# A change to a kernel

A Trainium2 kernel in raw Bass. Each change is traced through the code before it is run; then its result is given, and at the end why.

## The inputs

From the reference program:

~~~python
kernel_name = 'mk_prb_d1_jaxref_r8_3d8673'
~~~

The reference program's inputs, by name, type and shape:

~~~text
L0_attn_x: float32 [2, 1024, 256]
L0_attn_qkv_w: float32 [16, 48]
L0_attn_conv_w0: float32 [8, 1, 3, 3]
L0_attn_conv_b0: float32 [8]
L0_attn_conv_w1: float32 [8, 1, 3, 3]
L0_attn_conv_b1: float32 [8]
L0_attn_proj_w: float32 [16, 16]
L0_attn_proj_b: float32 [16]
L0_attn_ln_w: float32 [16]
L0_attn_ln_b: float32 [16]
L0_ffn_gate_weight: float32 [16, 256]
L0_ffn_e_score_correction_bias: float32 [16]
L0_ffn_gate_proj: float32 [16, 176, 256]
L0_ffn_up_proj: float32 [16, 176, 256]
L0_ffn_down_proj: float32 [16, 256, 176]
L0_ffn_shared_gate_w: float32 [352, 256]
L0_ffn_shared_up_w: float32 [352, 256]
L0_ffn_shared_down_w: float32 [256, 352]
~~~

## The kernel

This version passes the check below. Parts that the changes do not touch are left out, as marked.

~~~python
from contextlib import ExitStack
import concourse.bass as bass
from concourse import mybir
F32 = mybir.dt.float32
F32R = mybir.dt.float32r
I32 = mybir.dt.int32
ALU = mybir.AluOpType
ACT = mybir.ActivationFunctionType
AX = mybir.AxisListType
P = 128
B = 2
ROWS = 1024
H = 256
KT = H // P
T = B * ROWS
C = 16
TOK = H // C
# ... lines 18 to 20 left out
TOP = 6
# ... lines 22 to 24 left out
NBLK = 4
BT = T // NBLK
TILES = BT // P
SHARED = -(-SI // P)
UNITS = SHARED * NBLK
# ... lines 30 to 33 left out
NT = T * TOP // P + NE - 1
RT = NT + 1
KEEP = 8
REC = KT * 2 * I + 2 * H
XW = H + NE
RING = 7
LEAD = 4
LANES = 6
FLIGHT_AHEAD, FLIGHT = 2, 3
PACED = 40
YRING = 4
# ... lines 45 to 47 left out
MARKS = (5, 9, 12, 14, 15, 16)
PARTS = 7
READY = {0: MARKS[0] * TOP, MARKS[0] * TOP - NE + 1: MARKS[1] * TOP, MARKS[1] * TOP - NE + 1: TOK * TOP}
DONE = {first: min(mark * TOP + NE - 1, NT) for first, mark in zip((0,) + MARKS[1:], MARKS[1:])}
# ... lines 52 to 68 left out
XCHUNKS = ((0, 4), (4, 10), (10, 16))
# ... lines 70 to 75 left out
XN_OUT_AT = 32
FULL = T * TOP // P
PADS_AT = 2
PROJECTIONS_AT = {91 + j: (j,) for j in range(8)}
PROJECTION_WEIGHTS_AT = range(85, 89)
NORM_AT = 100
GROUPS = ((0, 3), (3, 6), (6, 9), (9, 12), (12, 14), (14, 15), (15, 16))
# ... lines 83 to 93 stand in the diff
    return sum(last - first for first, last, _ in (FETCHES[m] for m in range(n + 1) if place_of(m) == place_of(n)))
def quota_until(t):
    return min(sum(WINDOW_OPS) - AHEAD, 7 * min(t, SENT_BY) // 4 + (19 * max(t - SENT_BY, 0) + 9) // 10)
def attention_quota(t):
    return quota_until(t + 1) - quota_until(t)
def late_jobs(s):
    if s not in range(5):
# ... lines 101 to 109 left out
class Tally:
    def __init__(self):
        self.n = 0
    def add(self, k=1):
        self.n += k
    def value(self):
        return self.n
def build(nc, x, wall, wexp, consts, out):
    ctx = ExitStack()
    with ctx:
        cursor = [16512]
        def at(name, shape, dt=F32, offset=None):
            size = 4
            for n in shape[1:]:
                size *= n
            if offset is None:
                offset = cursor[0]
                cursor[0] += -(-size // 32) * 32
            return nc.alloc_sbuf_tensor_at(name, shape, dt, offset=offset)
        def sem(name):
# ... lines 130 to 136 stand in the diff
        upto_c = at("upto_c", [P, NE, TOK], F32R, prod_at + 1792 * 4)
        sc = at("sc", [P, HD * P])
        cst = at("cst", [P, CONSTS])
        ident = at("ident", [P, P])
        mask8 = at("mask8", [P, WIN])
        stats = at("stats", [P, TOK, 6])
        mv = at("mv", [P, TOK, 2])
        rstd = at("rstd", [P, TOK])
        expo = at("expo", [P, 8])
        idle = at("idle", [P, 1])
        gw = at("gw", [P, KT, 2 * NE], F32R)
        lane_f = at("lane_f", [P, 1])
        slot_i = at("slot_i", [P, KEEP * TOK], I32)
# ... lines 150 to 155 stand in the diff
        spare = at("spare", [P, WIDE * H], F32, blk_at)
        assert cursor[0] == blk_at + 4 * WIDE * H
        q_at = cursor[0]
        qkv = at("qkv", [P, 2 * B * COMBO])
        after_q, cursor[0] = cursor[0], q_at + 2 * COMBO * 4
        raw_at = cursor[0]
        raw = at("raw", [P, SHARED, WTILE])
# ... lines 163 to 165 left out
        zrow = at("zrow", [P, XW])
        assert cursor[0] <= after_q, cursor[0] - after_q
        cursor[0] = after_q
        xrow = at("xrow", [P, C * XW])
# ... lines 170 to 173 left out
        xg = at("xg", [P, RING, XW])
        assert cursor[0] <= t_at + T * 4
        cursor[0] = t_at + T * 4
        y_s = at("y_s", [P, YRING, H])
# ... lines 178 to 187 left out
        gat = at("gat", [P, FEW - 1, WIDE * H])
# ... lines 189 to 193 left out
        sil_at = cursor[0]
        sil = at("sil", [P, SILS, BT])
        in_lo = at("in_lo", [P, SILS, BT], F32R, sil_at)
        lt = at("lt", [2 * NE, LTS, 2 * P], F32, sil_at)
        both = at("both", [2 * NE, NE])
        tri = at("tri", [P, P], F32R)
        all1 = at("all1", [P, P], F32R)
# ... lines 201 to 206 stand in the diff
        guA = [ctx.enter_context(nc.psum_tensor(f"gate{i}", [P, BT], F32)) for i in range(2)]
        guB = [ctx.enter_context(nc.psum_tensor(f"up{i}", [P, BT], F32)) for i in range(2)]
        ps_y = ctx.enter_context(nc.psum_tensor("ps_y", [P, TILES * H], F32))
        misc = [ctx.enter_context(nc.psum_tensor(f"misc{i}", [P, 512], F32)) for i in range(2)]
        x_in = [sem(f"x_in{i}") for i in range(len(XCHUNKS))]
        cst_in, xn_out = sem("cst_in"), sem("xn_out")
        tail_zeros, pads_ok, pad_zeros = sem("tail_zeros"), sem("pads_ok"), sem("pad_zeros")
        xn_in, out_sp, out_act, w_in, tail_in = sem("xn_in"), sem("out_sp"), sem("out_act"), sem("w_in"), sem("tail_in")
        raw_in = [sem(f"raw_in{i}") for i in range(SHARED)]
        sent = [sem(f"sent{i}") for i in range(LANES)]
# ... lines 217 to 223 stand in the diff
        lt_ps, lt_sb, both_ok, logit_ps, sig_ok = sem("lt_ps"), sem("lt_sb"), sem("both_ok"), sem("logit_ps"), sem("sig_ok")
        qkv_ps, qkv_ok, qkv_odd = sem("qkv_ps"), sem("qkv_ok"), sem("qkv_odd")
        tables, tri_ok, sel_ok, prefix_ps, ediag_ok, erow_ps, rows_ok = (
            sem("tables"), sem("tri_ok"), sem("sel_ok"), sem("prefix_ps"), sem("ediag_ok"), sem("erow_ps"), sem("rows_ok"))
        slots_ok, weights_ok, norm_ok = sem("slots_ok"), sem("weights_ok"), sem("norm_ok")
        wsplit_hi, wsplit_lo = sem("wsplit_hi"), sem("wsplit_lo")
        g_ps, u_ps, sil_ok, m_ok, ihi_ok, ilo_ok, ilo_dve = (
            sem("g_ps"), sem("u_ps"), sem("sil_ok"), sem("m_ok"), sem("ihi_ok"), sem("ilo_ok"), sem("ilo_dve"))
        d_ok, y_ok = sem("d_ok"), sem("y_ok")
        first_ps, second_ps, xt_sb, gate_ok, mid_ok, it_sb, y_sb = (
            sem("first_ps"), sem("second_ps"), sem("xt_sb"), sem("gate_ok"), sem("mid_ok"), sem("it_sb"), sem("y_sb"))
        step, sub_ok, exp_ok, att_ok, attx_ok = sem("step"), sem("sub_ok"), sem("exp_ok"), sem("att_ok"), sem("attx_ok")
        at_ps, at_sb, z_ps, z_sb, sq_ok = sem("at_ps"), sem("at_sb"), sem("z_ps"), sem("z_sb"), sem("sq_ok")
        var_ok, dev_ok = sem("var_ok"), sem("dev_ok")
        row = cst[:, C_ROW:CONSTS]
        begins = sc[:, 0:5 * (PARTS + 1) * NE].rearrange("p (n e) -> p n e", n=5)
        seg = sc[:, HD * P - TOK * NE:]
        begins_left = sc[:, 5 * (PARTS + 1) * NE:HD * P - TOK * NE]
        xw = xrow[:, :].rearrange("p (c w) -> p c w", w=XW)
# ... lines 243 to 245 left out
        SC, VAL, PAIR, GS, GR, BEAT, EIGHT, SUM, ONE, TWO = 0, 256, 512, 896, 960, 1024, 1280, 1408, 1536, 1792
        MORE, SAME, COUNT = 512, 768, 1024
        prodf = prod[:, :, :].rearrange("p a b -> p (a b)")
        def area(a, n):
            return prodf[:, a:a + n]
        def ce(a):
            return area(a, 256).rearrange("p (c e) -> p c e", e=NE)
# ... lines 253 to 256 left out
        places = [gat[:, i, :] for i in range(FEW - 1)] + [spare[:, :], sc[:, 0:WIDE * H]] + [prod[:, i, H:H + WIDE * H] for i in range(2)]
        def bank(n):
            return (misc[1][:, :], ps_y[:, 0:2 * H], ps_y[:, 2 * H:4 * H])[n % 3]
        def normed(engine, n):
            both = sum(m in SHARED_NORMS for m in range(n + 1))
            engine.wait_ge(xn_ok, 2 * (n + 1) - both)
            if n in SHARED_NORMS:
                engine.wait_ge(xn_odd, both)
        def lt_bank(n):
            return (guA[0], guA[1], guB[0], guB[1])[n % LTS][0:2 * NE, 0:2 * P]
        def job_bank(n):
            if FIRST_JOBS <= n < EARLY_JOBS:
                return misc[1][:, :]
            if n < FIRST_JOBS:
                return (misc[1][:, :], ps_y[:, 0:2 * H], ps_y[:, 2 * H:4 * H])[n % 3]
            return (misc[1][:, :], misc[0][:, :], ps_y[:, 0:2 * H], ps_y[:, 2 * H:4 * H])[n % 4]
# ... lines 273 to 280 left out
        def landed(engine, lanes, n):
            for i, lane in enumerate(lanes):
                if len(range(i, n, LANES)):
                    engine.wait_ge(lane, 16 * len(range(i, n, LANES)))
        def zero_tiles(engine, t0, t1, done):
            engine.dma_start(xs_dram[t0 * P:t1 * P, :].rearrange("(t p) w -> p t w", p=P),
                             zrow[:, :].unsqueeze(1).to_broadcast([P, t1 - t0, XW])).then_inc(done, 16)
        def zero_pads(engine, queue, quads):
            engine.wait_ge(pads_ok, 1)
            engine.wait_ge(tail_zeros, 16)
            regs = [engine.alloc_register(f"pad_at{quads[0]}_{i}") for i in range(4)]
            for e in quads:
                queue.load(regs, pad_row[0:1, e:e + 4])
                for reg in regs:
                    row0 = queue.snap(reg, min_val=0, max_val=NT * P)
                    engine.dma_start(xs_dram[bass.ds(row0, P), :], zrow[:, :]).then_inc(pad_zeros, 16)
        def zeros_left(engine):
            engine.wait_ge(tail_zeros, 16)
            engine.wait_ge(pad_zeros, 16 * NE)
        def load_x(engine, n, b_of):
            c0, c1 = XCHUNKS[n]
            for run, b, r in lane_runs():
                if b == b_of:
                    engine.dma_start(yacc[run, c0 * H:c1 * H].rearrange("p (c w) -> p c w", w=H),
                                     x[b].rearrange("(c r) w -> r c w", c=C)[r, c0:c1, :]).then_inc(x_in[n], 16)
# ... lines 306 to 312 stand in the diff
                                     yacc[run, c0 * H:c1 * H].rearrange("p (c w) -> p c w", w=H)).then_inc(done, 16)
        block = ctx.enter_context(nc.Block())
        @block.sync
        def _(sp):
            for n in range(len(XCHUNKS)):
                load_x(sp, n, 0)
                if n == 1:
                    sp.dma_start(cst[:, :], consts).then_inc(cst_in, 16)
            for m in range(SHARED):
                sp.dma_start(raw[:, m, :], wall[m]).then_inc(raw_in[m], 16)
            sp.wait_ge(zeros, 1)
            zero_tiles(sp, FULL, NT + 1, tail_zeros)
            for e in range(TAIL):
                sp.dma_start(wrec[:, e * REC:(e + 1) * REC], wexp[:, e * REC:(e + 1) * REC]).then_inc(w_in, 16)
            zero_pads(sp, nc.sync, range(0, NE // 2, 4))
            sp.wait_ge(d_ok, UNITS)
# ... lines 329 to 334 stand in the diff
            def load_tile(t):
                if t in READY:
                    landed(sp, sent, READY[t])
                if t >= RING:
                    sp.wait_ge(mid_ok, t - RING + 1)
# ... lines 340 to 346 stand in the diff
                if t + LEAD < NT:
                    load_tile(t + LEAD)
                if t >= 3:
                    store_tile(t - 3)
                if t - XN_OUT_AT in range(2 * 4):
                    run, b, r = lane_runs()[t - XN_OUT_AT]
                    sp.dma_start(by_lane(xn_dram, b, r), xw[run, :, 0:H]).then_inc(xn_out, 16)
                if XN_AT <= t < XN_AT + 2 * 4:
                    sp.wait_ge(attx_ok, 16)
                    sp.wait_ge(xn_out, 16 * 8)
                    run, b, r = lane_runs()[t - XN_AT]
                    sp.dma_start(xn2[run, :], xn_dram[ROWS * b:ROWS * (b + 1), :].rearrange("(k m) w -> k (m w)", m=TOK)[r]
                                 ).then_inc(xn_in, 16)
            for i in range(len(OUT_CHUNKS)):
                store_out(sp, i, 0, out_sp)
            sp.wait_ge(out_sp, 16 * 4 * len(OUT_CHUNKS))
            for i in range(YRING):
                sp.wait_ge(put[i], 16 * len(range(i, NT, YRING)))
        @block.gpsimd
        def _(pool):
            nc.gpsimd.memset(ident[:, :], 0.0).then_inc(gen, 1)
            nc.gpsimd.memset(mask8[:, :], 1.0).then_inc(gen, 1)
            nc.gpsimd.memset(expo[:, :], -0.5).then_inc(gen, 1)
            nc.gpsimd.memset(zrow[:, :], 0.0).then_inc(zeros, 1)
            pool.wait_ge(gen, 3)
            nc.gpsimd.affine_select(out=ident[:, :], in_=ident[:, :], compare_op=ALU.not_equal, fill=1.0, base=0,
# ... lines 373 to 378 left out
            def power(q):
                c0, c1 = XCHUNKS[q]
                pool.wait_ge(stat, q + 1)
                nc.gpsimd.tensor_tensor(rstd[:, c0:c1], mv[:, c0:c1, 1], expo[:, 0:c1 - c0], ALU.pow).then_inc(rstd_ok, 1)
                pool.wait_ge(rstd_ok, q + 1)
                nc.gpsimd.tensor_tensor(mv[:, c0:c1, 0], mv[:, c0:c1, 0], rstd[:, c0:c1], ALU.mult).then_inc(shift_ok, 1)
# ... lines 385 to 414 left out
            for n in range(TOK * TOP):
                c, k = divmod(n, TOP)
                if n % (4 * TOP) == 0:
                    pool.wait_ge(slots_ok, c // 4 + 1)
                landed_one = n - (FLIGHT_AHEAD if n < PACED else FLIGHT)
                if landed_one >= 0:
                    pool.wait_ge(sent[landed_one % LANES], 16 * (landed_one // LANES + 1))
                if (n - PACED) * 3 // 5 > 0:
                    pool.wait_ge(mid_ok, (n - PACED) * 3 // 5)
                o = c * KEEP + k
                nc.gpsimd.indirect_dma_start(xs_dram[0:DONE[max(d for d in DONE if d <= c)] * P, :],
                                             bass.IndirectOffsetOnAxis(slot_i[:, o:o + 1], 0), xw[:, c, :], None
                                             ).then_inc(sent[n % LANES], 16)
# ... lines 428 to 445 stand in the diff
                act.wait_ge(raw_in[m], 16)
                nc.scalar.activation(w_hi[:, m, :], raw[:, m, :], ACT.Copy).then_inc(wsplit_hi, 1)
            def norm(n):
                act.wait_ge(shift_ok, [q for q in range(len(XCHUNKS)) if XCHUNKS[q][0] <= 2 * n][-1] + 1)
                for c in (2 * n,) if n in SHARED_NORMS else (2 * n, 2 * n + 1):
                    nc.scalar.activation(xw[:, c, 0:H], yacc[:, c * H:(c + 1) * H], ACT.Identity, bias=mv[:, c, 0:1],
# ... lines 452 to 501 left out
            nc.scalar.activation(area(SC, 256), misc[0][:, 0:TOK * NE], ACT.Sigmoid).then_inc(sig_ok, 1)
            for u in range(UNITS):
                first, second, last = late_jobs(u - 2)
                silu(u)
                for n in range(FIRST_JOBS) if u == 1 else first:
# ... lines 507 to 516 left out
            act.wait_ge(rows_ok, 2)
# ... lines 518 to 535 left out
            def result(t):
                if t + 2 in EXP_AT and t:
                    act.wait_ge(y_sb, t)
                act.wait_ge(second_ps, rounds(t, 3))
                if t >= YRING:
                    act.wait_ge(put[t % YRING], 16 * (t // YRING))
                elif t == 0:
                    act.wait_ge(qkv_ps, QKV_JOBS)
                nc.scalar.activation(y_s[:, t % YRING, :], ps_y[:, t % 2 * 2 * H:t % 2 * 2 * H + H], ACT.Copy).then_inc(y_sb, 1)
            def late_step(t):
                for b, piece in ATTX_AT.get(t, ()):
                    bt, br = divmod(b, 2)
                    if (b, piece) == (0, 0):
                        act.wait_ge(xn_out, 16 * 8)
                        landed(act, sent, TOK * TOP)
# ... lines 551 to 559 left out
                for j in TRANSPOSES_AT.get(t, ()):
                    bt, i = divmod(j, WIN)
                    act.wait_ge(at_ps, j + 1)
                    for l in range(2):
                        src = misc[j % 2][:, 0:2 * P].rearrange("p (h c a l) -> p l h c a", h=2, a=4, l=2)[:, l]
# ... lines 565 to 571 left out
                for j in PROJECTIONS_AT.get(t, ()):
                    act.wait_ge(z_ps, j + 1)
                    nc.scalar.activation(xrow[:, j * 512:(j + 1) * 512], misc[j % 2][:, :], ACT.Square).then_inc(sq_ok, 1)
# ... lines 575 to 578 left out
            for t in range(NT + 3):
                if t < NT:
                    gate(t)
                if 2 <= t < NT + 2 and t - 1 not in EXP_AT:
# ... lines 583 to 585 left out
                else:
                    if t >= 3:
                        result(t - 3)
                    if t + 2 < NT:
# ... lines 590 to 595 left out
        def _(pe):
            pe.wait_ge(masks, 1)
            for _ in range(WARM_UP):
                nc.tensor.matmul(guA[0][:, 0:P], ident[:, :], ident[:, :], start=True, stop=True)
            def transposes(n):
# ... lines 601 to 603 left out
                for i in range(2):
                    for k in range(KT):
                        o = (i * KT + k) * P
                        last = nc.tensor.transpose(bank(n)[:, o:o + P], xw[:, 2 * n + i, k * P:(k + 1) * P], ident[:, :])
# ... lines 608 to 618 left out
            def logits_back(n):
# ... lines 620 to 622 left out
                for i in range(2):
                    c = 2 * n + i
                    last = nc.tensor.matmul(misc[0][:, c * NE:(c + 1) * NE], lt[:, n % LTS, i * P:(i + 1) * P], both[:, :],
                                            start=True, stop=True, skip_group_check=True)
                last.then_inc(logit_ps, 1)
            def qkv_job(n):
                bt, i, jh = job(n)
                if n == 0:
                    pe.wait_ge(blk_ok, 1)
                    pe.wait_ge(lo_ok, VISITS)
                if n < FIRST_JOBS:
                    before = n - 3
                elif n < EARLY_JOBS:
                    before = n - 1 if n > FIRST_JOBS else FIRST_JOBS - 3
                else:
# ... lines 638 to 643 stand in the diff
                    if on_vector(before):
                        pe.wait_ge(qkv_odd, (before - EARLY_JOBS) // 4 + 1)
                    else:
                        pe.wait_ge(qkv_ok, before + 1 - max(before + 1 - EARLY_JOBS, 0) // 4)
                for q, (xs, ws) in enumerate(((xT_hi, blk_hi), (xT_lo, blk_hi), (xT_hi, blk_lo))):
                    last = nc.tensor.matmul(job_bank(n)[:, 0:3 * C * WIN], xs[:, jh, 2 * i + bt:T:16], ws[:, :], start=(q == 0), stop=(q == 2))
                last.then_inc(qkv_ps, 1)
            def prefix():
                pe.wait_ge(tri_ok, 1)
                wide = TOK * NE
                pe.wait_ge(sel_ok, 1)
                nc.tensor.matmul(misc[0][:, 0:wide], tri[:, :], selm[:, :], start=True, stop=False, skip_group_check=True)
                pe.wait_ge(sel_ok, 2)
                nc.tensor.matmul(misc[0][:, NE:wide].rearrange("p (c e) -> p c e", e=NE), all1[:, :],
                                 upto_c[:, :, 0:TOK - 1].rearrange("p e c -> p c e"), start=False, stop=True, skip_group_check=True)
                for n, mark in enumerate(MARKS):
                    last = nc.tensor.matmul(misc[0][:, wide + n * NE:wide + (n + 1) * NE], all1[:, :], upto_c[:, :, mark - 1],
                                            start=True, stop=True, skip_group_check=True)
                last.then_inc(prefix_ps, 1)
            def expert_rows():
# ... lines 664 to 669 stand in the diff
                    pe.wait_ge(m_ok, u - 1)
                else:
                    pe.wait_ge(lt_sb, VISITS)
                pe.wait_ge(lo_ok, VISITS if b else 2)
                pe.wait_ge(wsplit_lo, tile + 1)
                for a, (ps, done) in enumerate(((guA[u % 2], g_ps), (guB[u % 2], u_ps))):
                    for k in range(KT):
# ... lines 677 to 683 left out
            def down(u):
                tile, b = u % SHARED, u // SHARED
                first, final = tile == 0, tile == SHARED - 1
                if first and b:
                    pe.wait_ge(y_ok, b)
# ... lines 689 to 695 left out
                for t in range(TILES):
                    for q, (xs, ws) in enumerate(((in_hi[:, u % 2, :], w_hi), (in_hi[:, u % 2, :], w_lo), (in_lo[:, u % SILS, :], w_hi))):
                        last = nc.tensor.matmul(ps_y[:, t * H:(t + 1) * H], xs[:, t * P:(t + 1) * P],
                                                ws[:, tile, UP:WTILE], start=(first and q == 0 and t % 2 == 0),
                                                stop=(final and q == 2), skip_group_check=True)
                last.then_inc(d_ok, 1)
            for n in range(VISITS):
                transposes(n)
                if n == 1:
                    for _ in range(KEEP_WARM):
                        nc.tensor.matmul(guB[1][:, 0:P], ident[:, :], ident[:, :], start=True, stop=True)
# ... lines 707 to 719 left out
            prefix()
            for s in range(UNITS):
                if s + 2 < UNITS:
                    gate_up(s + 2, s)
                down(s)
                for n in late_jobs(s)[2]:
# ... lines 726 to 731 stand in the diff
                    pe.wait_ge(xt_sb, t - 1)
                for k in range(KT):
                    last = nc.tensor.transpose(guB[t % 2][:, k * P:(k + 1) * P], xg[:, t % RING, k * P:(k + 1) * P], ident[:, :])
                return last
            def gate_up_tile(t, record):
                pe.wait_ge(xt_sb, t + 1)
# ... lines 738 to 743 left out
            def middle(t):
                pe.wait_ge(mid_ok, t + 1)
                if t >= 2:
                    pe.wait_ge(y_sb, t - 1)
                elif t == 0:
                    pe.wait_ge(qkv_ok, QKV_JOBS - EARLY_JOBS // 4)
                    pe.wait_ge(qkv_odd, EARLY_JOBS // 4)
                for k in range(2):
                    o = t % 2 * 2 * H + H + k * P
                    last = nc.tensor.transpose(ps_y[0:HALF, o:o + P], inter_s[:, t % 2, k * HALF:(k + 1) * HALF], ident[:, :])
# ... lines 754 to 760 left out
            def transpose_attention(j):
# ... lines 762 to 765 left out
                for h in range(2):
                    a0 = bt * 2048 + i * 256 + h * P
                    last = nc.tensor.transpose(misc[j % 2][:, h * P:(h + 1) * P], xrow[:, a0:a0 + P], ident[:, :])
                last.then_inc(at_ps, 1)
            def project(j):
# ... lines 771 to 775 left out
                nc.tensor.matmul(misc[j % 2][:, :], ones[:, :], prow[:, :].unsqueeze(1).to_broadcast([2, 4, P]),
                                 start=True, stop=False, skip_group_check=True)
                for c in range(4):
                    last = nc.tensor.matmul(misc[j % 2][:, c * P:(c + 1) * P], attT[:, 2 * j + c // 2, c % 2], pblk[:, :],
                                            start=False, stop=True, skip_group_check=True)
                last.then_inc(z_ps, 1)
            pe.wait_ge(rows_ok, 2)
            sets = [[pe.alloc_register(f"w_of{s}_{i}") for i in range(4)] for s in range(2)]
# ... lines 784 to 791 left out
            for t in range(NT + 3):
                if t < NT:
                    if t % 4 == 0:
                        group = sets[t // 4 % 2]
                        nc.tensor.load(group, w_row[0:1, t:t + 4])
                        for i in range(4):
                            held[t + i] = nc.tensor.snap(group[i], min_val=0, max_val=(NE - 1) * REC)
                    last = gate_up_tile(t, held[t])
                if 2 <= t <= NT + 1:
                    last = middle(t - 2)
                if t <= NT + 1:
# ... lines 803 to 805 left out
                if t + 2 < NT:
                    last = columns(t + 2)
                last.then_inc(second_ps, 1)
                for j in TRANSPOSES_AT.get(t, ()):
                    transpose_attention(j)
                for j in PROJECTIONS_AT.get(t, ()):
                    project(j)
        @block.vector
        def _(dve):
            mine = Tally()
            def do(ins):
                ins.then_inc(step, 1)
                mine.add()
            def settle(but=0):
                dve.wait_ge(step, mine.value() - but)
# ... lines 821 to 823 left out
            def norms(q):
                c0, c1 = XCHUNKS[q]
                dve.wait_ge(x_in[q], 16 * 8)
                for j in range(c0, c1):
                    do(nc.vector.bn_stats(stats[:, j, :], yacc[:, j * H:(j + 1) * H]))
                settle()
                for j in range(c0, c1):
                    do(nc.vector.bn_aggr(mv[:, j, :], stats[:, j, :]))
                settle()
                do(nc.vector.tensor_scalar(mv[:, c0:c1, 0], mv[:, c0:c1, 0], -1.0, None, ALU.mult))
                nc.vector.tensor_scalar_add(mv[:, c0:c1, 1], mv[:, c0:c1, 1], LN_EPS).then_inc(stat, 1)
# ... lines 835 to 841 left out
            def norm(n):
                dve.wait_ge(shift_ok, [q for q in range(len(XCHUNKS)) if XCHUNKS[q][0] <= 2 * n][-1] + 1)
                c = 2 * n + 1
                nc.vector.tensor_scalar(xw[:, c, 0:H], yacc[:, c * H:(c + 1) * H], rstd[:, c:c + 1], mv[:, c, 0:1], ALU.mult, ALU.add
                                        ).then_inc(xn_odd, 1)
            def sum_of_both():
                dve.wait_ge(masks, 1)
                nc.vector.tensor_tensor(both[:, :], ident[0:2 * NE, 0:NE], ident[0:2 * NE, NE:2 * NE], ALU.add).then_inc(both_ok, 1)
# ... lines 850 to 855 left out
            def qkv_weights():
                dve.wait_ge(masks, 2)
                blk = area(PAIR, 3 * C * WIN)
# ... lines 859 to 865 left out
            def projection_weights():
                for a, part in enumerate((cst[:, C_PROJ:C_PROJ + C], row[:, R_PB:R_PB + C])):
                    mean = stats[:, 0, a:a + 1]
                    settle()
                    do(nc.vector.tensor_reduce(mean, part, AX.X, ALU.add))
# ... lines 871 to 878 left out
                do(nc.vector.tensor_scalar(ones[:, :], ident[0:2, :], 0.0, 1.0, ALU.mult, ALU.add))
# ... lines 880 to 884 left out
                do(nc.vector.tensor_scalar(hi_row, prow[:, 0:C].bitcast(F32), ident[0:2, 0:1], None, ALU.mult))
                settle()
                do(nc.vector.tensor_scalar(lo_row, lo_row, ident[0:2, 1:2], None, ALU.mult))
# ... lines 888 to 895 left out
            def ranks(values, n, dst):
                beats = area(BEAT, TOK * n * n).rearrange("p (c e f) -> p c e f", c=TOK, e=n)
                for e in range(n):
                    mine_e = values[:, :, e:e + 1]
                    if e:
                        do(nc.vector.tensor_tensor(beats[:, :, e, 0:e], values[:, :, 0:e],
                                                   mine_e.to_broadcast([P, TOK, e]), ALU.is_ge))
                    else:
                        settle()
                    do(nc.vector.tensor_tensor(beats[:, :, e, e:n], values[:, :, e:n],
                                               mine_e.to_broadcast([P, TOK, n - e]), ALU.is_gt))
                    yield
                settle()
                do(nc.vector.tensor_reduce(dst, beats, AX.X, ALU.add))
                yield
            def eights(values):
                settle()
                for c in range(TOK):
                    do(nc.vector.max(area(EIGHT + c * KEEP, KEEP), values[:, c, :]))
                    if c % 4 == 3:
                        yield
            def routing():
                dve.wait_ge(tri_ok, 1)
                dve.wait_ge(sig_ok, 1)
                do(nc.vector.tensor_tensor(ce(VAL), ce(SC), row[:, R_BIAS:R_BIAS + NE].unsqueeze(1).to_broadcast([P, TOK, NE]),
                                           ALU.add))
                yield
                v = area(VAL, 256).rearrange("p (n f) -> p n f", f=4)
                pr = area(PAIR, 384).rearrange("p (n s) -> p n s", s=6)
# ... lines 925 to 930 left out
                do(nc.vector.tensor_reduce(area(GS, 64), pr, AX.X, ALU.max))
                yield
                gr = area(GR, 64)
                for _ in ranks(area(GS, 64).rearrange("p (c g) -> p c g", g=4), 4, gr.rearrange("p (c g) -> p c g", g=4)):
# ... lines 935 to 940 left out
                for _ in eights(ce(VAL)):
                    yield
                sixth = area(EIGHT, KEEP * TOK).rearrange("p (c k) -> p c k", k=KEEP)[:, :, TOP - 1:TOP].to_broadcast([P, TOK, NE])
# ... lines 944 to 948 left out
                do(nc.vector.tensor_reduce(area(SUM, TOK), ce(MORE), AX.X, ALU.add))
                do(nc.vector.tensor_tensor_scan(area(COUNT, 256), seg[:, :], area(SAME, 256), 0.0, ALU.mult, ALU.add))
                yield
                tt(ce(COUNT), ce(COUNT), area(SUM, TOK).unsqueeze(2).to_broadcast([P, TOK, NE]), ALU.add)
                settle()
                do(nc.vector.scalar_tensor_tensor(area(SAME, 256), area(COUNT, 256), TOP + 0.5, area(SAME, 256), ALU.is_lt, ALU.mult))
                yield
                settle()
                nc.vector.tensor_tensor(selm[:, 0:TOK * NE], area(MORE, 256), area(SAME, 256), ALU.add).then_inc(sel_ok, 1)
                yield
                chosen = selm[:, 0:TOK * NE].bitcast(F32)
                total, comb = area(SUM, TOK), ce(ONE)
                dve.wait_ge(sel_ok, 1)
                by_expert = area(COUNT, 256)
                do(nc.vector.tensor_tensor(by_expert.rearrange("p (e c) -> p c e", c=TOK), ce(MORE), ce(SAME), ALU.add))
# ... lines 964 to 969 left out
                do(nc.vector.tensor_reduce(total, comb, AX.X, ALU.add))
# ... lines 971 to 975 left out
                nc.vector.scalar_tensor_tensor(xw[:, :, H:XW], comb, 2.5, total.unsqueeze(2).to_broadcast([P, TOK, NE]), ALU.mult,
                                               ALU.mult).then_inc(weights_ok, 1)
                yield
                counts = misc[0][:, TOK * NE:(TOK + len(MARKS)) * NE]
# ... lines 980 to 985 left out
                do(nc.vector.tensor_scalar(whole[:, :], whole[:, :], 7, None, ALU.logical_shift_right))
# ... lines 987 to 998 left out
                do(nc.vector.tensor_scalar(tiles[:, NE:PARTS * NE], upto[:, NE:PARTS * NE], float(P), None, ALU.mult))
                settle(1)
                do(nc.vector.tensor_scalar(shift[:, NE:2 * NE], shift[:, NE:2 * NE], float(P), 1.0, ALU.mult, ALU.add))
                settle()
                do(nc.vector.tensor_scalar(work[:, later], work[:, later], float(P), None, ALU.mult))
# ... lines 1004 to 1009 left out
                do(nc.vector.tensor_scalar(base, upto[0:1, PARTS * NE:], 1.0, float(P), ALU.max, ALU.mult))
                tt(inner, inner, work[0:1, later], ALU.mult)
                settle()
                do(nc.vector.tensor_reduce(end, inner.rearrange("p (n e) -> p e n", e=NE), AX.X, ALU.add))
# ... lines 1014 to 1018 left out
                def every(ap, n):
                    return ap[:, n * NE:(n + 1) * NE].unsqueeze(1).to_broadcast([P, TOK, NE])
                dve.wait_ge(weights_ok, 1)
                pos = misc[0][:, 0:TOK * NE].rearrange("p (c e) -> p c e", e=NE)
# ... lines 1023 to 1046 left out
                tt(area(TWO, 256), area(TWO, 256), chosen, ALU.mult)
                yield
                settle()
                for c in range(TOK):
                    do(nc.vector.max(area(EIGHT + c * KEEP, KEEP), ce(TWO)[:, c, :]))
                    if c % 4 == 3:
                        some = slice((c - 3) * KEEP, (c + 1) * KEEP)
                        settle()
# ... lines 1055 to 1060 stand in the diff
                do(nc.vector.tensor_reduce(one, tiles[:, every_part], AX.X, ALU.add))
                settle()
                do(nc.vector.tensor_scalar(whole[:, 0:1], one, -1.0, None, ALU.add))
                settle()
                do(nc.vector.tensor_scalar(whole[:, 1:2], whole[:, 0:1], NE - 1, None, ALU.bitwise_and))
                settle()
                do(nc.vector.tensor_copy(one, whole[:, 1:2]))
                settle()
                nc.vector.tensor_scalar(ediag[:, :], ident[:, :], one, None, ALU.mult).then_inc(ediag_ok, 1)
                yield
            def tile_experts():
                dve.wait_ge(weights_ok, 1)
# ... lines 1073 to 1078 stand in the diff
                nc.vector.tensor_tensor(sil[:, u % SILS, :], guB[u % 2][:, :], sil[:, u % SILS, :], ALU.mult).then_inc(m_ok, 1)
            def lo(u):
                dve.wait_ge(ihi_ok, u + 1)
                nc.vector.tensor_tensor(in_lo[:, u % SILS, :], sil[:, u % SILS, :], in_hi[:, u % 2, :].bitcast(F32), ALU.subtract
                                        ).then_inc(ilo_dve, 1)
            def y_sum(b):
                dve.wait_ge(d_ok, SHARED * (b + 1))
                for j in range(TILES):
                    c = TILES * b + j
                    acc = yacc[:, c * H:(c + 1) * H]
                    last = nc.vector.scalar_tensor_tensor(acc, ps_y[:, j * H:(j + 1) * H], row[:, R_LNB + c:R_LNB + c + 1], acc,
                                                          ALU.add, ALU.add)
                    if j + 1 < TILES:
                        do(last)
                last.then_inc(y_ok, 1)
# ... lines 1094 to 1115 left out
            def attention():
                kwq = "p (k w q) -> p k w q"
                for b in range(2 * B):
# ... lines 1119 to 1147 left out
                    do(nc.vector.tensor_reduce(tm, st, AX.X, ALU.max))
# ... lines 1149 to 1165 left out
                    do(nc.vector.tensor_reduce(rs, st, AX.X, ALU.add))
# ... lines 1167 to 1172 left out
                    def value(n, but):
                        pk = sk[:, n].rearrange("p (w q) -> p w q", q=WIN)
                        vk = vv.rearrange("p (d w k) -> p k d w", d=HD, k=WIN)[:, n]
                        tt(prod[:, n % 2, :].rearrange("p (d w q) -> p d w q", d=HD, q=WIN),
                           pk.unsqueeze(1).to_broadcast([P, HD, 16, WIN]), vk.unsqueeze(3).to_broadcast([P, HD, 16, WIN]),
                           ALU.mult, but)
                    for n in range(0, WIN, 2):
                        value(n, 1 if n else 0)
                        yield
                        value(n + 1, 1)
# ... lines 1183 to 1205 left out
            def tile_result(t):
                if t:
                    dve.wait_ge(y_sb, t)
                dve.wait_ge(second_ps, rounds(t, 3))
                if t >= YRING:
                    dve.wait_ge(put[t % YRING], 16 * (t // YRING))
                nc.vector.tensor_copy(y_s[:, t % YRING, :], ps_y[:, t % 2 * 2 * H:t % 2 * 2 * H + H]).then_inc(y_sb, 1)
# ... lines 1213 to 1215 left out
            def projected(j):
                dve.wait_ge(sq_ok, j + 1)
                nc.vector.tensor_tensor(Zt[:, 32 * j:32 * j + 32, :], misc[j % 2][:, :].rearrange("p (t c) -> p t c", c=C),
                                        row[:, R_LNW:R_LNW + C].unsqueeze(1).to_broadcast([P, 32, C]), ALU.mult).then_inc(z_sb, 1)
                do(nc.vector.tensor_reduce(var[:, 32 * j:32 * j + 32],
                                           xrow[:, j * 512:(j + 1) * 512].rearrange("p (t c) -> p t c", c=C), AX.X, ALU.add))
            def normalise():
# ... lines 1223 to 1238 left out
                for b in range(NBLK):
                    some = slice(TILES * b, TILES * b + TILES)
                    part = Zt[:, :, some]
                    acc = yacc[:, b * 1024:(b + 1) * 1024].rearrange("p (c t) -> p c t", c=TILES)
                    tt(part, part, dev.unsqueeze(2).to_broadcast([P, 2 * P, TILES]), ALU.mult)
                    yield
# ... lines 1245 to 1250 stand in the diff
                    yield
            sums, parts = Tally(), Tally()
            def add_results(n):
                first, last, _ = FETCHES[n]
                acc = yacc[:, first * H:last * H]
                dve.wait_ge(got[place_of(n)], 16 * fetched(n))
                if sums.value():
                    dve.wait_ge(added, sums.value())
                if parts.value():
                    dve.wait_ge(norm_ok, parts.value())
                nc.vector.tensor_tensor(acc, acc, places[place_of(n)][:, 0:(last - first) * H], ALU.add).then_inc(added, 1)
                sums.add()
            route = routing()
            heads = attention()
            for u in range(-1, UNITS):
                if u >= 0:
                    mult(u)
                for _ in range(ROUTE_PLAN.get(u, 0)):
                    next(route, None)
                if u > LO_POOL:
                    lo(u - 1)
                if u == UNITS - 1:
                    lo(u)
                if u >= SHARED + 1 and (u - 1) % SHARED == 0:
                    y_sum(u // SHARED - 1)
# ... lines 1276 to 1284 stand in the diff
                next(heads)
            assert AHEAD == sum(HEADS_PLAN.values()) + EARLY_JOBS // 4
            dve.wait_ge(qkv_ps, QKV_JOBS)
            late = normalise()
            weights = projection_weights()
            sets = [[dve.alloc_register(f"weight_of{s}_{i}") for i in range(4)] for s in range(2)]
            dve.wait_ge(rows_ok, 2)
            for t in range(NT):
                if t % 4 == 0:
                    group = sets[t // 4 % 2]
                    nc.vector.load(group, e_row[0:1, t:t + 4])
                    held = [nc.vector.snap(r, min_val=H, max_val=H + NE - 1) for r in group]
# ... lines 1297 to 1300 left out
                    if t >= 3:
                        tile_result(t - 3)
                    tile_columns(t + 2)
                for _ in range(attention_quota(t)):
                    next(heads)
                if t in PROJECTION_WEIGHTS_AT:
# ... lines 1307 to 1321 stand in the diff
    import numpy as np
    import concourse.bacc as bacc
    from concourse.bass_utils import run_bass_kernel_spmd as run
    a = {k: np.asarray(v) for k, v in inputs.items()}
    def tiles_up(w):
        w = np.concatenate([w, np.zeros((-len(w) % P, H), w.dtype)])
# ... lines 1328 to 1350 left out
    args = [nc.dram_tensor(k, v.shape, mybir.dt.from_np(v.dtype), kind="ExternalInput").ap() for k, v in arrays.items()]
    o = nc.dram_tensor("out", (B, ROWS, H), F32, kind="ExternalOutput").ap()
# ... lines 1353 to 1355 left out
~~~

## The check

Each version is built for the chip and then run in the instruction-level simulator with its race detector on. The run must end, and the outputs must be finite and agree with the reference within bounds. A version can fail by a data race, a semaphore race, a deadlock, NaN or inf, wrong values, a read of memory that it has not written, or a refusal by the build. The simulator fills memory that was never written with NaN and refuses most reads of bytes that still belong to an earlier tile.

## Change 1, to the kernel above

~~~diff
--- before.py
+++ after.py
@@ -83,11 +83,11 @@
 WIDE = 3
 FETCHES = tuple((first, last, k) for first, last in GROUPS for k in range(TOP))
 FEW, PLACES = 4, 7
-ADD_AT = {}
-for _n in range(24):
-    ADD_AT.setdefault(76 + 14 * _n // 9, []).append(_n)
+COUNTED = 4
+OWN = COUNTED * TOP
+TOPS_AT, COUNTS_AT = 8, 10
 def place_of(n):
-    return n % FEW if n < 2 * FEW else n % PLACES
+    return n % FEW if n < OWN else n % PLACES
 def before_at(n):
     return next((m for m in range(n - 1, -1, -1) if place_of(m) == place_of(n)), None)
 def fetched(n):
@@ -130,7 +130,6 @@
             return ctx.enter_context(nc.semaphore(name))
         xn_dram = nc.dram_tensor("xn_dram", [T, H], F32).ap()
         xs_dram = nc.dram_tensor("xs_dram", [(NT + 1) * P, XW], F32).ap()
-        y_dram = nc.dram_tensor("y_dram", [NT * P, H], F32).ap()
         yacc = at("yacc", [P, TOK * H])
         prod_at = cursor[0]
         prod = at("prod", [P, 2, HD * P])
@@ -150,6 +149,7 @@
         w_row = at("w_row", [1, RT], I32)
         e_row = at("e_row", [1, RT], I32)
         pad_row = at("pad_row", [1, NE], I32)
+        done_row = at("done_row", [1, COUNTED], I32)
         blk_at = cursor[0]
         blk_hi = at("blk_hi", [P, 3 * C * WIN], F32R)
         blk_lo = at("blk_lo", [P, 3 * C * WIN], F32R)
@@ -201,6 +201,10 @@
         selm = at("selm", [P, TOK * NE], F32R)
         ediag = at("ediag", [P, P], F32R)
         whole = at("whole", [P, (len(MARKS) + 1) * NE], I32)
+        tops = at("tops", [P, TOK])
+        top = at("top", [TOK, 1])
+        last_f = at("last_f", [1, TOK])
+        last_i = at("last_i", [1, COUNTED], I32)
         assert cursor[0] <= after_w, cursor[0] - after_w
         cursor[0] = after_w
         assert cursor[0] <= 229344, cursor[0]
@@ -217,7 +221,9 @@
         xg_in = [sem(f"xg_in{i}") for i in range(RING)]
         put = [sem(f"put{i}") for i in range(YRING)]
         got = [sem(f"got{i}") for i in range(PLACES)]
-        added = sem("added")
+        added, pool_added = sem("added"), sem("pool_added")
+        rows_at = sem("rows_at")
+        tops_ok, tops_ps, top_ok, last_ps, done_ok = sem("tops_ok"), sem("tops_ps"), sem("top_ok"), sem("last_ps"), sem("done_ok")
         masks, zeros, gen, stat = sem("masks"), sem("zeros"), sem("gen"), sem("stat")
         rstd_ok, shift_ok, xn_ok, xn_odd = sem("rstd_ok"), sem("shift_ok"), sem("xn_ok"), sem("xn_odd")
         proj_ok, gw_ok, blk_ok, tp, hi_ok, lo_ok = sem("proj_ok"), sem("gw_ok"), sem("blk_ok"), sem("tp"), sem("hi_ok"), sem("lo_ok")
@@ -306,7 +312,9 @@
         def store_out(engine, i, b, done):
             c0, c1 = OUT_CHUNKS[i]
             engine.wait_ge(norm_ok, (c1 - 1) // TILES + 1)
-            engine.wait_ge(added, TOP * sum(first < c1 for first, _ in GROUPS))
+            engine.wait_ge(pool_added, min(OWN, TOP * sum(first < c1 for first, _ in GROUPS)))
+            if TOP * sum(first < c1 for first, _ in GROUPS) > OWN:
+                engine.wait_ge(added, TOP * sum(first < c1 for first, _ in GROUPS) - OWN)
             for run, b_of, r in lane_runs():
                 if b_of == b:
                     engine.dma_start(out[b].rearrange("(c r) w -> r c w", c=C)[r, c0:c1, :],
@@ -329,6 +337,7 @@
             sp.wait_ge(erow_ps, 1)
             sp.wait_ge(rows_ok, 2)
             sp.wait_ge(weights_ok, 1)
+            sp.wait_ge(done_ok, 1)
             sp.wait_ge(m_ok, UNITS)
             sp.dma_start(wrec[:, TAIL * REC:], wexp[:, TAIL * REC:]).then_inc(tail_in, 16)
             sp.wait_ge(qkv_ps, QKV_JOBS - WIN)
@@ -340,7 +349,7 @@
                 sp.dma_start(xg[:, t % RING, :], xs_dram[t * P:(t + 1) * P, :]).then_inc(xg_in[t % RING], 16)
             def store_tile(t):
                 sp.wait_ge(y_sb, t + 1)
-                sp.dma_start(y_dram[t * P:(t + 1) * P, :], y_s[:, t % YRING, :]).then_inc(put[t % YRING], 16)
+                sp.dma_start(xs_dram[t * P:(t + 1) * P, 0:H], y_s[:, t % YRING, :]).then_inc(put[t % YRING], 16)
             for t in range(LEAD):
                 load_tile(t)
             for t in range(NT + 3):
@@ -428,18 +437,40 @@
             def stored(c):
                 for i in range(YRING):
                     pool.wait_ge(put[i], 16 * len(range(i, DONE[c], YRING)))
+            def own_sum(n):
+                first, last, _ = FETCHES[n]
+                acc = yacc[:, first * H:last * H]
+                pool.wait_ge(got[place_of(n)], 16 * fetched(n))
+                if n:
+                    pool.wait_ge(pool_added, n)
+                nc.gpsimd.tensor_tensor(acc, acc, places[place_of(n)][:, 0:(last - first) * H], ALU.add).then_inc(pool_added, 1)
+            landed(pool, sent, TOK * TOP)
+            nc.gpsimd.tensor_scalar(slot_i[:, :], slot_i[:, :], float(XW), None, ALU.mult).then_inc(rows_at, 1)
+            pool.wait_ge(rows_at, 1)
+            pool.wait_ge(y_ok, NBLK)
+            pool.wait_ge(done_ok, 1)
+            counted = [nc.gpsimd.value_load(done_row[0:1, g:g + 1], min_val=YRING + 1, max_val=NT) for g in range(COUNTED)]
             for n, (first, last, k) in enumerate(FETCHES):
-                if k == 0 and first in DONE:
+                if k == 0 and n < OWN:
+                    pool.wait_ge(y_sb, counted[n // TOP])
+                    nc.gpsimd.tensor_tensor(expo[:, 0:1], expo[:, 1:2], expo[:, 2:3], ALU.mult)
+                elif k == 0 and first in DONE:
                     stored(first)
-                if before_at(n) is not None:
-                    pool.wait_ge(added, before_at(n) + 1)
+                if before_at(n) is not None and before_at(n) < OWN:
+                    pool.wait_ge(pool_added, before_at(n) + 1)
+                elif before_at(n) is not None:
+                    pool.wait_ge(added, before_at(n) + 1 - OWN)
                 elif n >= FEW:
                     pool.wait_ge(att_ok, 2 * B)
                 for c in range(first, last):
                     o, there = c * KEEP + k, (c - first) * H
                     nc.gpsimd.indirect_dma_start(places[place_of(n)][:, there:there + H], None,
-                                                 y_dram[0:DONE[max(d for d in DONE if d <= first)] * P, :],
+                                                 xs_dram[0:DONE[max(d for d in DONE if d <= first)] * P, :].rearrange("r (w o) -> (r w) o", o=1),
                                                  bass.IndirectOffsetOnAxis(slot_i[:, o:o + 1], 0)).then_inc(got[place_of(n)], 16)
+                if 1 <= n < OWN:
+                    own_sum(n - 1)
+                if n == OWN - 1:
+                    own_sum(n)
         @block.scalar
         def _(act):
             def split_hi(m):
@@ -638,6 +669,7 @@
                     before = n - 4 if n >= EARLY_JOBS + 4 else EARLY_JOBS - 1
                 if n == EARLY_JOBS + 1:
                     pe.wait_ge(rows_ok, 2)
+                    pe.wait_ge(done_ok, 1)
                 if n == EARLY_JOBS + 2:
                     pe.wait_ge(y_ok, NBLK)
                 if before >= 0:
@@ -664,6 +696,14 @@
                 pe.wait_ge(ediag_ok, 1)
                 nc.tensor.matmul(misc[0][:, 384:512], all1[:, :], ediag[:, :], start=True, stop=True,
                                  skip_group_check=True).then_inc(erow_ps, 1)
+            def column_tops():
+                pe.wait_ge(tops_ok, 1)
+                pe.wait_ge(rows_ok, 2)
+                nc.tensor.transpose(misc[0][0:TOK, 0:P], tops[:, :], ident[:, :]).then_inc(tops_ps, 1)
+            def tops_in_row():
+                pe.wait_ge(top_ok, 1)
+                nc.tensor.matmul(misc[0][0:1, P:P + TOK], top[:, :], ident[0:TOK, 0:TOK], start=True, stop=True,
+                                 skip_group_check=True).then_inc(last_ps, 1)
             def gate_up(u, between):
                 tile, b = u % SHARED, u // SHARED
                 if u >= 2:
@@ -726,6 +766,10 @@
                     qkv_job(n)
                 if s == ROWS_AT:
                     expert_rows()
+                if s == TOPS_AT:
+                    column_tops()
+                if s == COUNTS_AT:
+                    tops_in_row()
             def columns(t):
                 pe.wait_ge(xg_in[t % RING], 16 * (t // RING + 1))
                 if t >= 2:
@@ -1055,6 +1099,8 @@
                         nc.vector.tensor_scalar(slot_i[:, some], area(EIGHT + some.start, 4 * KEEP), -1.0, None, ALU.add
                                                 ).then_inc(slots_ok, 1)
                         yield
+                settle()
+                nc.vector.tensor_copy(tops[:, :], area(EIGHT, TOK * KEEP).rearrange("p (c k) -> p c k", k=KEEP)[:, :, 0]).then_inc(tops_ok, 1)
                 one = work[:, 0:1]
                 do(nc.vector.tensor_scalar(tiles[:, every_part], begin[:, every_part], lane_f[:, 0:1], None, ALU.is_le))
                 settle()
@@ -1073,6 +1119,19 @@
                 dve.wait_ge(erow_ps, 1)
                 nc.vector.tensor_scalar(w_row[:, :], misc[0][0:1, 384:384 + RT], float(REC), None, ALU.mult).then_inc(rows_ok, 1)
                 nc.vector.tensor_scalar(e_row[:, :], misc[0][0:1, 384:384 + RT], float(H), None, ALU.add).then_inc(rows_ok, 1)
+            def column_max():
+                dve.wait_ge(tops_ps, 1)
+                nc.vector.tensor_reduce(top[:, :], misc[0][0:TOK, 0:P], AX.X, ALU.max).then_inc(top_ok, 1)
+            def tiles_done():
+                dve.wait_ge(last_ps, 1)
+                groups = last_f[0:1, 0:COUNTED]
+                do(nc.vector.tensor_reduce(groups, misc[0][0:1, P:P + COUNTED * WIDE].rearrange("p (g c) -> p g c", c=WIDE), AX.X, ALU.max))
+                settle()
+                do(nc.vector.tensor_scalar(last_i[:, :], groups, P - 1.0, None, ALU.add))
+                settle()
+                do(nc.vector.tensor_scalar(last_i[:, :], last_i[:, :], 7, None, ALU.logical_shift_right))
+                settle()
+                nc.vector.tensor_scalar(done_row[:, :], last_i[:, :], float(YRING), None, ALU.add).then_inc(done_ok, 1)
             def mult(u):
                 dve.wait_ge(u_ps, u + 1)
                 dve.wait_ge(sil_ok, u + 1)
@@ -1245,6 +1304,7 @@
                     tt(part, part, xt[:, :, some], ALU.add)
                     yield
                     settle()
+                    dve.wait_ge(pool_added, min(OWN, TOP * sum(first < (b + 1) * TILES for first, _ in GROUPS)))
                     dve.wait_ge(added, sums.value())
                     nc.vector.tensor_tensor(acc, acc, part.rearrange("p t c -> p c t"), ALU.add).then_inc(norm_ok, 1)
                     parts.add()
@@ -1276,9 +1336,12 @@
                 if u == ROWS_AT + 2:
                     assert next(route, None) is None
                     tile_experts()
+                if u == TOPS_AT + 2:
+                    column_max()
                 for _ in range(HEADS_PLAN.get(u, 0)):
                     next(heads)
             y_sum(NBLK - 1)
+            tiles_done()
             zeros_left(dve)
             for i in range(EARLY_JOBS // 4):
                 qkv_store(EARLY_JOBS + 4 * i + 3)
@@ -1307,15 +1370,13 @@
                     next(weights, None)
                 for j in PROJECTIONS_AT.get(t - 1, ()):
                     projected(j)
-                for n in ADD_AT.get(t, ()):
-                    add_results(n)
                 if t >= NORM_AT:
                     next(late)
             assert next(heads, None) is None
             for i, _ in enumerate(late):
                 if i % 2:
-                    add_results(sums.value())
-            for n in range(sums.value(), len(FETCHES)):
+                    add_results(OWN + sums.value())
+            for n in range(OWN + sums.value(), len(FETCHES)):
                 add_results(n)
 EXP_AT = {next(t for t in range(1, NT) if quota_until(t - 1) >= sum(WINDOW_OPS[:b]) + 17 - AHEAD): b for b in range(2 * B)}
 def kernel(**inputs):
~~~

### Trace

1. Hunks in order.
- Constants: `ADD_AT` goes; `COUNTED = 4`, `OWN = 24`, `TOPS_AT = 8`, `COUNTS_AT = 10`; `place_of` switches from 4 to 7 places at n = 24.
- `y_dram` goes. New SBUF: `done_row`, `tops`, `top`, `last_f`, `last_i`.
- New semaphores: `pool_added`, `rows_at`, `tops_ok`, `tops_ps`, `top_ok`, `last_ps`, `done_ok`.
- `store_out` waits on `pool_added` and `added`. SP waits `done_ok` before the `wrec` tail load. `store_tile` writes `xs_dram[..., 0:H]`.
- Pool: `own_sum`, scaling of `slot_i`, register waits on `y_sb`, gathers from a flat view of `xs_dram`.
- PE: `column_tops`, `tops_in_row` in `misc[0]`, and a `done_ok` wait at job `EARLY_JOBS + 1`.
- DVE: `tops` copy, `column_max`, `tiles_done`, a `pool_added` wait in `normalise`, and `add_results` from n = 24 only.

2. Count arithmetic. `DONE` zips (0,9,12,14,15,16) with (9,12,14,15,16), giving 69, 87, 99, 105, 111 tiles. Slots are `EIGHT - 1`, so column 0 of each eight is highest slot + 1. `column_max` takes the maximum over 128 tokens, and `tiles_done` the maximum over three columns. With m = slot + 1, (m + 127) >> 7 equals slot // 128 + 1, the number of leading tiles needed. Slot 5000: 5128 >> 7 = 40, and tile 39 ends at row 5119. Values under 14208 are exact in fp32. Adding `YRING` gives at least 5 and at most 87 + 4 = 91, below NT = 111, so the `y_sb` wait can be met.

3. Does `y_sb >= count + 4` prove that the stores landed, when only `put` follows a DMA? Writing y tile t requires `put[t % YRING] >= 16 * (t // YRING)` on both writers, ACT in `result` and DVE in `tile_result`. For count 40 the wait is 44, so tiles 40 to 43 were written, having waited for the puts of tiles 36 to 39; earlier puts are covered by the same counts. The Trainium skill (DMA page) says the full 16 means the data landed. Could ACT and DVE increments pass each other? `middle(t)` waits `y_sb >= t - 1`, and the existing `sp.wait_ge(y_sb, t + 1)` depends on the same tile order. Closed by the `put` waits.

4. Can a y store destroy token rows still wanted? `store_tile(t)` waits `y_sb >= t + 1`; that y came from `columns(t)`, which waited for `xg_in` of tile t, so the load had landed. Other tiles are other rows. Late scatters declare `xs_dram[0:69 * P]`, overlapping by declaration. The READY scheme already loads tile 0 after 30 scatters while the rest, paced by `mid_ok` up to 33, still write, and a loaded tile cannot be the target of an outstanding scatter without corrupting that load. The store follows the load, so it inherits the same order. The pads, too, must precede the load.

5. Flat gather. `slot_i` is multiplied by XW = H + NE = 272 once all 96 scatters landed; the largest is about 14207 * 272 = 3,864,304, below 2^24, exact. `rows_at` is waited for before use. The view "r (w o) -> (r w) o" makes each index an element offset, and the output `[P, H]` takes 256 elements from it. These are columns 0:H, just what `store_tile` writes. The row ends within 272, so no bound is passed. Whether the builder accepts a width-1 source with a 256-wide destination is not shown; it remains a risk.

6. Places. For n < 24, place n % 4. n = 4 waits `pool_added >= 1`; `own_sum(0)` was issued at n = 1. n = 23: `before_at` is 19, waits 20; `own_sum(18)` and `own_sum(19)` were issued at 19 and 20. Then sums 22 and 23 follow. n = 24: place 3, before 23, waits 24. n = 25 to 27: places 4 to 6, no predecessor, wait `att_ok`. n = 28: place 0, before 20, waits 21. n = 31: place 3, before 24, waits `added >= 1`. `fetched` counts cumulatively by place. Place 3 is `spare` over `blk_hi`; first use needs `y_sb >= 5`, and `result(0)` had waited `qkv_ps` at QKV_JOBS. Closed.

7. `yacc` between Pool and DVE. Pool waits `y_ok` NBLK before any sum, and consecutive sums are chained by `pool_added`. `normalise`: b = 0 touches columns 0 to 3 and waits for 12, covering groups (0,3) and (3,6); b = 1 waits 18; b = 2 and 3 wait 24. Later Pool groups touch other columns. DVE sums from n = 24 cover columns 12 to 15 only. `store_out` splits the same total at 24. Does DVE block Pool in turn? `normalise` starts at t = 100, while Pool needs `y_sb` at most 91, made by about t = 94. `att_ok` is needed only after all 24 Pool sums.

8. `misc[0]`. `column_tops` waits `rows_ok >= 2`, so DVE has read the expert row, and `tops_ok` follows its last reading of positions. `tops_in_row` waits `top_ok`, the DVE read. The next PE user, job `EARLY_JOBS + 1`, waits `done_ok`, after the last reading. Is there a bank conflict? PE and DVE alternate at every step, so no. The transpose is [128,16] into `misc[0][0:16, 0:128]`; the matmul is K = 16, M = 1 into columns 128 to 143. Both are legal.

9. Cycle over units. PE at s = 8 issues `gate_up(10, 8)` and `down(8)`, then waits `tops_ok` and `rows_ok`. DVE can reach u = 10, since `mult(10)` needs `gate_up(10, 8)` and ACT's `sil_ok` for unit 10, and PE has issued `gate_up(10, 8)` and `down(8)` before it waits. `column_max` runs there, and PE at s = 10 gets `top_ok`. `down(10)` may need `lo(10)` at u = 11, which DVE reaches because `tops_ps` came at s = 8. ROWS_AT and SI are left out: ROWS_AT at most 8 and UNITS at least 11 are needed. `tiles_done` follows `y_sum(NBLK - 1)`. Would job `EARLY_JOBS + 1` wait before the last `down`? `late_jobs` yields jobs only for s < 5, before any `rows_ok` that this job already waited on could plausibly come; its lines are left out.

10. Lifetimes. The new tiles sit beside `whole`, under `after_w`; the added SP wait on `done_ok` protects them from the `wrec` tail load. `done_row` lies in persistent space, 32 bytes. The growth is small and the totals cannot be formed. The copy of `tops` is preceded by `settle()`, so EIGHT is complete.

11. The dummy Pool `tensor_tensor` writes `expo[:, 0:1]` from columns 1 and 2, set by the `gen` memset. The `pow` readers finished under `rstd_ok`. Nothing reads the result later. `own_sum` is SBUF only, legal for Pool.

12. End of DVE. Eighteen sums remain after OWN, against 19 before (the removed table reached 76 + 35 = 111 for n = 23, outside the loop). The `late` loop's odd trips must not exceed 18; only some yields are printed, and 11 are spent from t = 100.

13. Weighing. No certain fault was found. The riskiest access is the gather of rows stored moments earlier, closed by `act.wait_ge(put[t % YRING], 16 * (t // YRING))` behind the `y_sb` count. What remains is builder acceptance of the flat view and register wait, and the hidden ROWS_AT. The forecast is a pass.

Verdict before the run: it passes the check (chance of passing: 75 in 100).

### Result

The version passed the check. It also gave the right result on a Trainium2 chip.

## Why change 1 passed

A near version deadlocked:

~~~text
DeadlockException: Deadlock detected!
simulate(): machine quiescent with 5 timeline(s) still parked — deadlock:
  Core 0: PL waits for an instruction of its own.
  Core 0: PL is stuck at I-1585 (RegisterMove, just before kernel.py:467): pool_added (Sem141) is 23 and must be >= 24. PL I-1592 (TensorTensor, kernel.py:446) would add 1, but comes 5 instructions after this wait, on the same engine.
  Core 0: PE is stuck at I-10361 (EventSemaphore, just after kernel.py:800): barrier_Pool_Activation_PE_DVE_SP_release (Sem97) is 0 and must be >= 1. PL I-10368 (EventSemaphore) would add 4, but comes 57 instructions after I-1585, where PL is stuck.
[cut]
~~~

From that version to this one:

~~~diff
--- before.py
+++ after.py
@@ -468,6 +468,8 @@
                                                  xs_dram[0:DONE[max(d for d in DONE if d <= first)] * P, :].rearrange("r (w o) -> (r w) o", o=1),
                                                  bass.IndirectOffsetOnAxis(slot_i[:, o:o + 1], 0)).then_inc(got[place_of(n)], 16)
-                if 1 <= n <= OWN:
+                if 1 <= n < OWN:
                     own_sum(n - 1)
+                if n == OWN - 1:
+                    own_sum(n)
         @block.scalar
         def _(act):
~~~

The tightest place is the switch from four places to seven. For n = 24, `place_of` gives 24 % 7 = 3. The last earlier user of place 3 is n = 23 (23 % 4 = 3). Pool therefore executes `pool.wait_ge(pool_added, before_at(n) + 1)` with value 24 before it gathers over that buffer.

Only Pool increments `pool_added`, so the 24th increment, from `own_sum(23)`, must stand before that wait in Pool's own stream. `if n == OWN - 1:` with `own_sum(n)` puts it at the end of trip 23, after `own_sum(22)`.

The near version had `if 1 <= n <= OWN:` and no such tail. Trips 1 to 23 then issued sums 0 to 22, and sum 23 came only after the gathers of trip 24. The message shows this: `pool_added` is 23 and must be >= 24, and I-1592 (TensorTensor) would add 1 but comes 5 instructions after the stuck I-1585 on the same engine. PE's stuck barrier follows from that.

The deciding rule, that a wait holds back later instructions of its own engine, is in the message; the Trainium skill's PSUM page also calls the GpSimdE queue strict FIFO. The version also gave the right result on a chip.

The trace in hindsight. The forecast was right. Step 6 decided it: it found that n = 24 waits for 24 and that sums 22 and 23 are issued before.

Step 4 is false in "Late scatters declare `xs_dram[0:69 * P]`": that holds for columns up to 8, while columns 9 to 15 declare 87, 99, 105 or 111 tiles. Its argument does not depend on that number.

Steps 8, 9 and 12 rest partly on left-out lines: the later users of `misc[0]`, `ROWS_AT`, `late_jobs` and the count of yields. Step 9's "could plausibly come" is a guess.

The result settles the doubts about the flat gather view, the register wait, `ROWS_AT` and the odd trips of `late`. Step 13 ranks another access as riskiest, but step 6 had closed this one.

To carry over. When a change moves buffer-freeing additions onto the engine that also issues the refills, list that engine's waits and increments in program order, above all at the trip where the buffer rotation changes. Each count that only this engine raises must have its increments issued earlier in that stream than the wait for it.
